# A change to a kernel

A Trainium2 kernel in raw Bass for eight cores. Each change is traced through the code before it is run; then its result is given, and at the end why.

## The kernel

This version passes the check below. Parts that the changes do not touch are left out, as marked.

~~~python
from collections import namedtuple
from contextlib import ExitStack
import numpy as np
import concourse.bass as bass
from concourse import mybir
from concourse.alu_op_type import AluOpType as ALU
F32 = mybir.dt.float32
F16 = mybir.dt.float16
BF16 = mybir.dt.bfloat16
U32 = mybir.dt.uint32
ACT = mybir.ActivationFunctionType
AX = mybir.AxisListType
CORES = 8
BATCH, SEQ, C = 4, 256, 512
P = 128
TILES = SEQ // P
CH = C // P
QT = (TILES, 1)
HEADS, HD = 32, 16
KV_HEADS = 8
GROUP = 4
PAIRS = GROUP // 2
GROUPS = HEADS // GROUP
# ... lines 24 to 27 left out
VW = 2 * HD + 1
EXPERTS = 8
# ... lines 30 to 33 left out
STEPS = 3 * CH
FIRST = 5
WHOLE = 2
XS, WS = 16.0, 128.0
OUT = 1.0 / (XS * WS)
# ... lines 39 to 41 left out
ROUTER_AT = EXPERTS
A_AT = EXPERTS + LORA
W_SMALL = A_AT + LORA * RANK
SLOTS = 6
EXTRA = 5
# ... lines 47 to 50 left out
def build(nc, a):
    ctx = ExitStack()
    with ctx:
        def sb(name, shape, dt=F32):
            return ctx.enter_context(nc.sbuf_tensor(name, shape, dt))
        def ps(name, shape, dt=F32):
            return ctx.enter_context(nc.psum_tensor(name, shape, dt))
        w_all = sb("w_all", [P, EXPERTS, 2, CH, 512], F16)
        w_o0 = sb("w_o0", [P, 2, CH, C], F16)
# ... lines 60 to 64 left out
        bias = sb("bias", [P, 2, 512], F16)
        slots = sb("slots", [P, SLOTS, SLOT])
        const = sb("const", [P, W_CONST])
        rope0 = const[:, ROPE0:COS1].rearrange("p (t n) -> p t n", t=TILES)
# ... lines 69 to 80 left out
        xn = sb("xn", [P, TILES, C])
# ... lines 82 to 91 left out
        x_nat = ffn[:].rearrange("p t n -> p (t n)").bitcast(F16).rearrange("p (i t n) -> p i t n", i=2, t=TILES)
        aT = [sb(f"aT{l}", [P, 2, CH, P * QT[l]], F16) for l in range(2)]
# ... lines 94 to 97 left out
        vs = [sb("vs0", [P, TILES, HEADS, VW], F16), sb("vs1", [P, TILES, KV_HEADS, VW], F16)]
# ... lines 99 to 104 left out
        rot, cosx = p32, p32[:, W_QKV1:2 * W_QKV1]
# ... lines 106 to 141 left out
        psO = ps("psO", [P, 512])
# ... lines 143 to 154 left out
        pieces, until = [], {}
        def block_of(e):
            return (e + LATE) % EXPERTS
        def weight(name, dst, src, at, width):
# ... lines 159 to 161 left out
            until[name] = len(pieces)
        def small_weight(name, dst, src):
            pieces.append((dst, src))
            until[name] = len(pieces)
        for part in range(3):
# ... lines 167 to 176 stand in the diff
        small_weight("b", w_b[:], a["w_b"])
        N = len(pieces)
        late = [w_o0[:].rearrange("p a c n -> p (a c n)").bitcast(F32), w_qkv1[:].rearrange("p a c n -> p (a c n)").bitcast(F32)]
# ... lines 180 to 197 left out
        def staged(i):
            again = 0 if i < SLOTS + EXTRA else (i - SLOTS - EXTRA) // SLOTS + 1
            return s[f"staged{slot_no(i)}"], 16 * (again + 1)
        split_by = [until["exp0"] + k for k in range(2 * GROUPS + 2)]
        class Pieces:
            count = WHOLE
            def until(self, up_to):
                lo, self.count = self.count, max(self.count, up_to)
                return range(lo, self.count)
        def heads(x, lo, hi):
            return x[:, lo:hi].rearrange("p (h d) -> p h d", d=HD)
# ... lines 209 to 211 left out
            return qs[0][:, t] if l == 0 else qs[1][:, 0, part // 2 * HEADS // 2:(part // 2 + 1) * HEADS // 2]
        def stacked(l, part, lo, hi):
            src = heads(rot, lo, hi)
# ... lines 215 to 221 stand in the diff
            return t + 1 if l == 0 else TILES - t
        def maxima_before(n):
# ... lines 224 to 255 stand in the diff
                        ("y", 0): 4, ("y", 1): 3, ("gate", 0): 4, ("gate", 1): 3}
        def program(job, start, run0, between, run1):
            for x in start:
                job(START_BANK.get(x, 0), *x)
# ... lines 260 to 271 left out
        def queries(x, pair):
            return qT[x.group % 2][:, pair, :] if x.layer == 0 else qT1[:, x.group, pair, :]
        def keys(x, pair):
# ... lines 275 to 320 left out
        def _(pool):
# ... lines 322 to 336 left out
            def clear(l):
                for t in range(TILES):
                    pool.memset(ks[l][:, t, :, MAXROW:FLAG], 1.0)
                    last = pool.memset(ks[l][:, t, :, FLAG + 1:BLK], 0.0)
                for t in range(QT[l]):
                    pool.memset(qs[l][:, t, :, MAXROW:FLAG], 0.0)
                    last = pool.memset(qs[l][:, t, :, FLAG + 1:BLK], 0.0)
                last.then_inc(s[f"cleared{l}"], 1)
            def clear_keys():
                pool.wait_ge(s["expert"], UNITS)
# ... lines 347 to 349 left out
            pool.memset(upper[:], XS).then_inc(s["upper"], 1)
# ... lines 351 to 353 left out
            def rms(l, t):
                pool.wait_ge(s[f"var{l}"], done(l, t))
                pool.tensor_tensor(rstd[:, t:t + 1], var_eps[:, t:t + 1], minus_half[:, t:t + 1], ALU.pow).then_inc(s[f"rstd{l}"], 1)
# ... lines 357 to 365 stand in the diff
                        m = number0(t, part)
                        lo, hi = 512 * m, 512 * (m + 1)
                    else:
                        m, lo, hi = PROJ1[t, part]
                    pool.wait_ge(s[f"qk_hi{l}"], m + 1)
                    dst, src, low = stacks(l, t, part), stacked(l, part, lo, hi), (2 if part == 1 else 1) * HD
                    pool.tensor_tensor(dst[..., low:low + HD], src, dst[..., 0:HD], ALU.subtract).then_inc(s[f"qk_lo{l}"], 1)
            def low_parts(x):
# ... lines 374 to 379 left out
                pool.tensor_tensor(low_place(x)[:, 0:w], exact_place(x)[:, 0:w], high_place(x)[:, 0:w],
                                   ALU.subtract).then_inc(s["p_lo"], 1)
            def run0(these):
                pool.wait_ge(s["gather"], 2)
# ... lines 384 to 387 left out
            def run1(these):
                for x in these:
# ... lines 390 to 396 stand in the diff
            so_far = Pieces()
            def split(up_to):
                for i in so_far.until(up_to):
                    act.wait_ge(*staged(i))
                    if i == until[f"exp{EXPERTS - 1}"]:
                        act.wait_ge(s["w_lo"], halves(SLOTS + EXTRA))
                    if i == until[f"exp{EXPERTS - LATE - 1}"]:
                        act.wait_ge(s["v_ps"], TILES)
                    dst, src = piece(i)
                    act.activation(dst[:, 0], src, ACT.Copy, scale=WS).then_inc(s["w_hi"], 1)
            def job(bank, kind, *at):
# ... lines 408 to 411 left out
                elif kind == "turn":
                    l, t = at
                    act.wait_ge(s[f"xt_ps{l}"], done(l, t))
                    if l == 0:
                        act.activation(x32T[:, :, t * P:(t + 1) * P], ps.rearrange("p (c n) -> p c n", c=CH),
                                       ACT.Copy, scale=XS * WS).then_inc(s["x_32"], 1)
                    act.activation(xT[:, 0, :, t * P:(t + 1) * P], ps.rearrange("p (c n) -> p c n", c=CH),
                                   ACT.Copy, scale=XS).then_inc(s[f"xt_hi{l}"], 1)
                elif kind == "proj":
                    l, t, part = at
                    if l == 0 and part < 2:
                        m = number0(t, part)
                        act.wait_ge(s["proj0"], m + 1)
# ... lines 425 to 427 left out
                        act.activation(dst2[:, :, 0], src2[:, :, 1], ACT.Copy, scale=rope0[:, t, 1:2])
                        act.activation(dst2[:, :, 1], src2[:, :, 0], ACT.Copy, scale=rope0[:, t, 2:3]).then_inc(s["rot"], 1)
                    elif l == 0:
# ... lines 431 to 437 stand in the diff
                    if l == 0:
                        m = number0(t, part)
                        lo, hi = 512 * m, 512 * (m + 1)
                    else:
                        m, lo, hi = PROJ1[t, part]
                    dst = stacks(l, t, part)
                    act.wait_ge(s[f"rope{l}"], m + 1)
                    act.activation(dst[..., 0:HD], stacked(l, part, lo, hi), ACT.Copy).then_inc(s[f"qk_hi{l}"], 1)
                    if l == 1:
                        j = 1 if part == 1 else 2
                        act.activation(dst[..., j * HD:(j + 1) * HD], stacked(l, part, lo, hi), ACT.Copy).then_inc(s["qk_again1"], 1)
                elif kind == "gather" and at[0] == 0:
                    act.wait_ge(s["gather"], 1)
                    for c in range(CH):
                        last = act.activation(xs[0][c][:], psBW[:, c // 2, SEQ * (c % 2):SEQ * (c % 2 + 1)], ACT.Copy)
                    last.then_inc(s["xs_hi"], 1)
                elif kind == "chosen":
# ... lines 455 to 460 stand in the diff
                    act.activation(y_split[:, 0, t, :], ffn[:, t, :], ACT.Copy, scale=OUT).then_inc(s["y_hi"], 1)
                elif kind == "choose" and at[0] == 1:
                    act.wait_ge(s["r_bias"], 1)
                    act.activation(r_exp[:], logits[1][:, 0, 0:LORA], ACT.Exp, bias=r_bias[:, 0:1]).then_inc(s["r_exp"], 1)
                elif kind == "gate":
                        t, = at
                        act.wait_ge(s["y_ps"], done(1, t))
                        act.activation(th[:, t, :], ps, ACT.Tanh, scale=0.5 * OUT).then_inc(s["th0"], 1)
                elif kind == "queries" and at[0] == 0:
                    act.wait_ge(s["queries1"], 1)
                    act.activation(qT1[:, 0:GROUPS // 2, :, :], half.rearrange("p (g j n) -> p g j n", j=PAIRS, n=P),
                                   ACT.Copy).then_inc(s["q_in"], 1)
# ... lines 473 to 483 left out
            def turned(x):
                act.wait_ge(s["t1"], x.n + 1)
                act.activation(qT[x.group % 2][:], turned_queries(x.layer), ACT.Copy)
                if x.n > 1:
                    act.wait_ge(s["st"], x.n - 1)
                dst, src = kT[x.group % 2], tT[:, K_AT:K_AT + PAIRS * SEQ].rearrange("p (j n) -> p j n", j=PAIRS)
                act.activation(dst[BLK:P, :, 1, :], src[BLK:P], ACT.Copy).then_inc(s["q_t"], 1)
# ... lines 491 to 493 left out
            def softmax(x, part):
                n, w = x.n, score_banks(x.layer)
                scale = HD ** -0.5 if x.layer == 0 else 1.0 / HD
                src = scores_place(x).rearrange("p a n -> p (a n)")
                if part == 0:
# ... lines 499 to 501 left out
                    act.activation(high_place(x), src, ACT.Exp, scale=scale).then_inc(s["p_hi"], 1)
                else:
# ... lines 504 to 507 left out
                    act.activation(exact_place(x), src, ACT.Exp, scale=scale).then_inc(s["p32"], 1)
            def chunk_hi(x):
                l, c = x.layer, x.group // 2
# ... lines 511 to 527 stand in the diff
                    softmax(these[k], 1)
                    if k == 0:
                        job(6, "chosen")
                    split(split_by[2 * k + 3])
                job(0, "split_y", 0)
                split(until["q1"])
                job(0, "split_y", 1)
                chunk_hi(these[GROUPS - 1])
            def run1(these):
                for x in beside1[0]:
# ... lines 538 to 554 left out
        def _(dve):
# ... lines 556 to 559 left out
            def split(up_to):
                for i in so_far.until(up_to):
                    dst, src = piece(i)
                    dve.wait_ge(s["w_hi"], halves(i + 1))
                    dve.scalar_tensor_tensor(out=dst[:, 1], in0=src, scalar=WS, in1=dst[:, 0],
                                             op0=ALU.mult, op1=ALU.subtract).then_inc(s["w_lo"], 1)
            def norm_stats(l, t):
                dve.bn_stats(stats[:, t, :], x0[:, t, :]).then_inc(s[f"bn{l}"], 1)
            def norm_var(l, lo, hi, count):
                dve.wait_ge(s[f"bn{l}"], count)
                for t in range(lo, hi):
                    dve.bn_aggr(mv[:, t, :], stats[:, t, :]).then_inc(s[f"mv{l}"], 1)
                dve.wait_ge(s[f"mv{l}"], count)
                dve.tensor_scalar(var_eps[:, lo:hi], mv[:, lo:hi, 1], EPS, None, ALU.add).then_inc(s[f"var{l}"], 1)
            def norm_x(l, t):
                dve.wait_ge(s[f"rstd{l}"], done(l, t))
                dve.tensor_scalar(xn[:, t, :], x0[:, t, :], mv[:, t, 0:1], rstd[:, t:t + 1],
                                  ALU.subtract, ALU.mult).then_inc(s[f"xn{l}"], 1)
# ... lines 578 to 591 left out
            def choose():
# ... lines 593 to 632 left out
            def gates():
# ... lines 634 to 646 left out
                dve.tensor_tensor(each, each, r_gate[:].unsqueeze(2).broadcast_to([P, LORA, RANK]), ALU.mult).then_inc(s["mid"], 1)
# ... lines 648 to 650 left out
                dve.tensor_tensor(mid16[:, 1, :], mid[:], mid16[:, 0, :], ALU.subtract).then_inc(s["mid_lo"], 1)
            def flags():
                dve.wait_ge(s["const"], 16)
                for l in range(2):
                    n_k = (HEADS, 2 * KV_HEADS)[l]
                    dve.tensor_copy(ks[l][:, 0, :, FLAG], shut.broadcast_to([P, n_k]))
                    dve.memset(ks[l][:, 1, :, FLAG], 0.0)
                    if l == 0:
# ... lines 659 to 664 stand in the diff
                    split(*at)
                elif kind == "flags":
                    flags()
                elif kind == "var":
                    t, = at
                    norm_var(1, t, t + 1, done(1, t))
                elif kind == "norm1":
                    norm_x(1, *at)
                elif kind == "turn":
                    l, t = at
                    tok = slice(t * P, (t + 1) * P)
                    dve.wait_ge(s[f"xt_hi{l}"], done(l, t))
# ... lines 677 to 708 left out
                elif kind == "proj":
                    l, t, part = at
                    if l == 0 and part < 2:
# ... lines 712 to 714 left out
                        dve.scalar_tensor_tensor(out=dst, in0=ps, scalar=rope0[:, t, 0:1], in1=dst,
                                                 op0=ALU.mult, op1=ALU.add).then_inc(s["rope0"], 1)
                    if l == 1:
                        n_h, half = KV_HEADS if part == 1 else HEADS // 2, HD // 2
                        w = HD * n_h
# ... lines 720 to 727 stand in the diff
                                                      sin1[:, t, lo:lo + half].unsqueeze(1).broadcast_to([P, n_h, half]), ALU.mult)
                        last_.then_inc(s["swap"], 1)
                        dve.tensor_tensor(heads(cosx, at_lo, at_hi), heads(ps, 0, w),
                                          cos1[:, t, :].unsqueeze(1).broadcast_to([P, n_h, HD]), ALU.mult).then_inc(s["cosx"], 1)
                        dve.wait_ge(s["swap"], m + 1)
# ... lines 733 to 743 stand in the diff
                    if u:
                        dve.wait_ge(s["mixed"], u)
# ... lines 746 to 748 left out
                    dst = ffn[:].rearrange("p t n -> p (t n)")[:, bass.ds(in_second(u) * (C // EXPERTS), C)] if u < EXPERTS else ffn[:, 1, :]
                    dve.scalar_tensor_tensor(out=dst, in0=ps, scalar=mine[:, u:u + 1], in1=dst,
                                             op0=ALU.mult, op1=ALU.add).then_inc(s["mixed"], 1)
                elif kind == "gate":
                    t, = at
                    dve.wait_ge(s["th0"], done(1, t))
                    dve.scalar_tensor_tensor(out=ffn[:, t, :], in0=th[:, t, :], scalar=1.0, in1=ps,
                                             op0=ALU.add, op1=ALU.mult).then_inc(s["gated0"], 1)
# ... lines 757 to 766 left out
                    dve.tensor_tensor(x0[:, t, :], x0[:, t, :], ffn[:, t, :], ALU.add).then_inc(s["resid"], 1)
# ... lines 768 to 797 left out
            def maxima(x, lo=0, hi=3):
                at, first, q = maxima_before(x.n), GROUP * x.group, qs[x.layer]
                for j in range(lo, min(hi, score_banks(x.layer))):
                    dve.wait_ge(s["s_ps"], at + j + 1)
                    if x.layer == 0 and j == 0:
                        out, src = q[:, 0, first:first + GROUP, MAXROW], psS[:, at % 2, :].rearrange("p (h k) -> p h k", h=GROUP)
                    else:
                        pair = j - (x.layer == 0)
                        out = q[:, QT[x.layer] - 1, first + PAIRS * pair:first + PAIRS * (pair + 1), MAXROW]
                        src = psS[:, (at + j) % 2, :].rearrange("p (h k) -> p h k", h=PAIRS)
                    dve.tensor_reduce(out, src, AX.X, ALU.max, negate=True).then_inc(s["s_max"], 1)
            def outputs(x):
                l, g, n = x
                w = QT[l]
                if n:
                    dve.wait_ge(s[f"attn{(n - 1) // GROUPS}"], (n - 1) % GROUPS + 1)
                dve.wait_ge(s["pv"], n + 1)
                dve.reciprocal(recip[:, 0:w], o_ps[:, 0:w, :, HD]).then_inc(s["recip"], 1)
                dve.wait_ge(s["recip"], n + 1)
                if g % 2 == 0 and g:
                    dve.wait_ge(s[f"at_ps{l}"], g // 2)
                at = GROUP * HD * (g % 2)
                dst = attn[l][:, :, at:at + GROUP * HD].rearrange("p t (h d) -> p t h d", d=HD)
                dve.tensor_tensor(dst, o_ps[:, 0:w, :, 0:HD], recip[:, 0:w].unsqueeze(3).broadcast_to([P, w, GROUP, HD]),
                                  ALU.mult).then_inc(s[f"attn{l}"], 1)
            def low_rest(x):
                lo, hi = low_share(x), 512 * score_banks(x.layer)
                dve.wait_ge(s["p32"], x.n + 1)
                dve.wait_ge(s["pv"], last_low(x))
                dve.tensor_tensor(low_place(x)[:, lo:hi], exact_place(x)[:, lo:hi], high_place(x)[:, lo:hi],
                                  ALU.subtract).then_inc(s["p_lo_rest"], 1)
            def chunk_lo(x):
                l, c = x.layer, x.group // 2
                dve.wait_ge(s[f"at_hi{l}"], c + 1)
                dve.scalar_tensor_tensor(out=aT[l][:, 1, c, :], in0=turned_chunk(l), scalar=XS, in1=aT[l][:, 0, c, :],
                                         op0=ALU.mult, op1=ALU.subtract).then_inc(s[f"at_lo{l}"], 1)
            loaded = []
            def in_second(u):
# ... lines 836 to 872 stand in the diff
                    if k + 1 < GROUPS:
                        maxima(these[k + 1])
                    if 1 < k < GROUPS:
                        outputs(these[k - 2])
# ... lines 877 to 888 left out
            dve.memset(ones[:], XS).then_inc(s["ones"], 1)
# ... lines 890 to 892 left out
            for l in range(2):
                dve.memset(vs[l][:, :, :, HD:HD + 1], 1.0)
            dve.memset(logits[1][:, :, LORA:8], NEG)
# ... lines 896 to 906 stand in the diff
            def keep_warm(out, n):
# ... lines 908 to 914 stand in the diff
                at = slice(t * P, (t + 1) * P)
                steps = [(c, i, j) for c in range(CH) for i, j in ((0, 0), (0, 1), (1, 0))]
                for c, i, j in steps[slice(*part)]:
# ... lines 918 to 927 stand in the diff
                return last_
            def unit_product(out, u):
                w = w_all[:, block_of(u)] if u < EXPERTS else w_all[:, bass.ds((loaded[0] + LATE - 1) & (EXPERTS - 1), 1)].rearrange("p e i c n -> p (e i) c n")
                at = bass.ds(((EXPERTS - loaded[0] + u) & EXPERTS) * (P // EXPERTS), P) if u < EXPERTS else slice(P, 2 * P)
                steps = [(c, i, j) for c in range(CH) for i, j in ((0, 0), (0, 1), (1, 0))]
                for c, i, j in steps:
                    last_ = pe.matmul(out, xs[i][c][:, at], w[:, j, c, :], start=(c, i, j) == steps[0], stop=(c, i, j) == steps[-1])
# ... lines 935 to 946 left out
            def turn_qk(x):
                g, n = x.group, x.n
                if g == 0:
                    pe.wait_ge(s["qk_lo0"], 2 * TILES)
                    pe.wait_ge(s["qk_again0"], 2 * TILES)
                    pe.wait_ge(s["cleared0"], 1)
                    pe.wait_ge(s["flags"], 1)
                if n > 1:
                    pe.wait_ge(s["qm_t"], n - 1)
                turn_q(x)
                for t in range(TILES):
                    for j in range(PAIRS):
                        at, h = K_AT + j * SEQ + t * P, GROUP * g + 2 * j
                        last = pe.transpose(tT[:, at:at + P], ks0[:, t, h:h + 2, :].rearrange("p h k -> p (h k)"), ident16[:])
                last.then_inc(s["t1"], 1)
            def scores(x, lo=0, hi=3):
                l, k, n = x
                used = maxima_before(n)
                if l == 0:
                    pe.wait_ge(s["k_t"], n + 1)
                elif k % (GROUPS // 2) == 0:
                    pe.wait_ge(s["q_in"], k // (GROUPS // 2) + 1)
                    pe.wait_ge(s["k_in"], 2 * (k // (GROUPS // 2) + 1))
                for i in range(lo, min(hi, score_banks(l))):
                    u = used + i
                    free(1 + u % 2)
                    if u > 1:
                        pe.wait_ge(s["s_max"], u - 1)
                    bank = psS[:, u % 2, :]
                    if l == 0 and i == 0:
                        pe.matmul(bank.rearrange("p (h k) -> p h k", h=GROUP), identb[:], mask_qk[:].unsqueeze(1).broadcast_to([P, GROUP, P]),
                                  start=True, stop=False, skip_group_check=True)
                        for j in range(PAIRS):
                            last = pe.matmul(bank[:, 2 * P * j:2 * P * (j + 1)].rearrange("p (h k) -> p h k", h=2), queries(x, j)[:, 0:P],
                                             keys(x, j)[:, :, 0:P], start=False, stop=True, skip_group_check=True)
                        last.then_inc(s["s_ps"], 1)
                    else:
                        j = i - (l == 0)
                        bank = bank.rearrange("p (h k) -> p h k", h=2)
                        pe.matmul(bank[:, :, P:SEQ], identb[:], mask_qk[:].unsqueeze(1).broadcast_to([P, 2, P]), start=True, stop=False,
                                  skip_group_check=True)
                        pe.matmul(bank, queries(x, j)[:, P * (QT[l] - 1):P * QT[l]], keys(x, j), start=False, stop=True,
                                  skip_group_check=True).then_inc(s["s_ps"], 1)
# ... lines 990 to 1044 left out
            def turn_chunk(x):
# ... lines 1046 to 1052 left out
                for t in range(QT[l]):
                    last_ = pe.transpose(turned_chunk(l)[:, t * P:(t + 1) * P], attn[l][:, t, :], ident32)
                last_.then_inc(s[f"at_ps{l}"], 1)
            def taken(kind, *at):
                if kind == "turn":
                    return s[f"xt_lo{at[0]}"], done(*at)
                if kind == "small":
                    return (s["logits0"], TILES) if at[0] == 0 else (s["mid_raw"], 1)
# ... lines 1061 to 1067 stand in the diff
                if kind in ("queries", "keys"):
                    return (s["q_in"], at[0] + 1) if kind == "queries" else (s["k_in"], 2 * (at[0] + 1))
                if kind == "out0_rest":
# ... lines 1071 to 1076 stand in the diff
                    return s[("xs_hi", "xs_lo")[at[0]]], 1
                if kind == "sel":
                    return s["mine"], 1
# ... lines 1080 to 1083 left out
                    pe.wait_ge(*held.pop(bank))
            def job(bank, kind, *at, lo=0, hi=STEPS):
                if not on_pe((kind, *at)):
# ... lines 1087 to 1095 stand in the diff
                    held[(4, 0)[at[0]]] = taken(kind, *at)
                if kind == "turn":
                    l, t = at
                    pe.wait_ge(s[f"xn{l}"], done(l, t))
                    for c in range(CH):
                        last_ = pe.transpose(ps[:, c * P:(c + 1) * P], xn[:, t, c * P:(c + 1) * P], ident32)
                    last_.then_inc(s[f"xt_ps{l}"], 1)
                elif kind == "small":
                    l, = at
                    pe.wait_ge(s["w_lo"], halves(until["small"]))
                    pe.wait_ge(s[f"xt_lo{l}"], TILES)
                    for i in range(QT[l]):
                        width = EXPERTS if l == 0 else W_SMALL - ROUTER_AT
                        last_ = product(ps[:, width * i:width * (i + 1)], xT, i + TILES - QT[l], w_small, (0, ROUTER_AT)[l])
                    last_.then_inc(s[f"small{l}"], 1)
                elif kind == "proj":
                    l, t, part = at
                    if l == 0:
                        if part:
                            for at_lo, at_hi, late_ in ((0, STEPS // 2, 1), (STEPS // 2, STEPS, 0)):
                                if lo <= at_lo and at_hi <= hi:
                                    pe.wait_ge(s["w_lo"], halves(until[f"qkv0_{part}"] - late_))
                                    if part == 1:
                                        pe.wait_ge(s["xt_lo0"], t + 1)
                                    last_ = product(ps, xT, t, w_all[:, part], 0, part=(at_lo, at_hi))
                        else:
                            last_ = whole_product(ps, t)
                        if hi == STEPS:
                            last_.then_inc(s["v_ps"] if part == 2 else s["proj0"], 1)
                    else:
                        w, row, b_at, w_at = (256, B_KV, 0, 512) if part == 1 else (256, B_Q, 128 * part, 128 * part)
                        pe.wait_ge(s["w_lo"], halves(until["kv1" if part == 1 else "q1"]))
# ... lines 1128 to 1133 stand in the diff
                    for t in range(TILES):
                        out = ps[:, EXPERTS * t:EXPERTS * (t + 1)]
                        for k in range(TILES):
# ... lines 1137 to 1140 left out
                    for k in range(TILES):
                        last_ = pe.matmul(ps[:, EXPERTS * TILES:EXPERTS * (TILES + 1)], ones[:], below[:, k, :], start=k == 0, stop=k == TILES - 1)
                    last_.then_inc(s["ranks"], 1)
                elif kind == "gather":
# ... lines 1145 to 1147 left out
                    for c in range(CH):
                        out = psBW[:, 2 * i + c // 2, SEQ * (c % 2):SEQ * (c % 2 + 1)]
                        for t in range(TILES):
                            last_ = pe.matmul(out, x_nat[:, i, t, c * P:(c + 1) * P], perm[:, t, :], start=t == 0, stop=t == TILES - 1)
                    last_.then_inc(s["gather"], 1)
                elif kind == "sel":
                    for n in range(TILES):
                        for t in range(TILES):
                            last_ = pe.matmul(ps[:, EXPERTS * n:EXPERTS * (n + 1)], perm[:, t, n * P:(n + 1) * P], chosen[:, t, :], start=t == 0, stop=t == TILES - 1)
                    last_.then_inc(s["sel"], 1)
                elif kind == "chosen":
# ... lines 1159 to 1162 left out
                    for t in range(TILES):
                        at = SEQ * TILES + t * P
                        last_ = pe.transpose(half[0:EXPERTS, at:at + P], chosen[:, t, :], ident16[:])
# ... lines 1166 to 1173 left out
                elif kind == "y":
# ... lines 1175 to 1183 left out
                    for j in range(2):
                        for n in range(TILES):
                            last_ = pe.matmul(ps, permT[:, n, at], y_split[:, j, n, :], start=False, stop=j == 1 and n == TILES - 1)
                    last_.then_inc(s["y_ps"], 1)
                elif kind == "out0":
                    t, = at
# ... lines 1190 to 1200 stand in the diff
                    hf, = at
                    pe.wait_ge(s["qk_lo1"], PROJ1[1, 2 * hf][0] + 1)
                    pe.wait_ge(s["qk_again1"], PROJ1[1, 2 * hf][0] + 1)
                    pe.wait_ge(s["cleared1"], 1)
                    for j in range(HEADS // 4):
                        h = HEADS // 2 * hf + 2 * j
                        last_ = pe.transpose(half[:, j * P:(j + 1) * P], qs[1][:, 0, h:h + 2, :].rearrange("p h k -> p (h k)"), ident16[:])
                    last_.then_inc(s["queries1"], 1)
                elif kind == "keys":
                    hf, = at
                    pe.wait_ge(s["qk_lo1"], PROJ1[0, 1][0] + 1)
                    pe.wait_ge(s["qk_again1"], PROJ1[0, 1][0] + 1)
                    for h in range(KV_HEADS // 2):
                        for t in range(TILES):
                            last_ = pe.transpose(half[:, h * SEQ + t * P:h * SEQ + (t + 1) * P],
# ... lines 1216 to 1221 left out
                elif kind == "delta":
                    pe.wait_ge(s["w_lo"], halves(N))
                    pe.wait_ge(s["s_max"], maxima_before(TILES * GROUPS))
                    pe.wait_ge(s["midT"], 1)
                    for j in range(2):
                        last_ = pe.matmul(ps, midT[0:(P, P // 2)[j], :], w_b[0:(P, P // 2)[j], j, :], start=j == 0, stop=j == 1)
                    last_.then_inc(s["delta"], 1)
                elif kind == "out1":
                    pe.wait_ge(s["w_lo"], halves(until["o1"]))
                    pe.wait_ge(s["at_lo1"], hi // 3)
                    last_ = product(ps, aT[1], 0, w_o1, 0, start=False, part=(lo, hi))
                    if hi == STEPS:
# ... lines 1234 to 1250 stand in the diff
                        pe.wait_ge(s["k_t"], k + 2)
                    turn_q(these[k]).then_inc(s["t2"], 1)
                    if k + 1 < GROUPS:
                        scores(these[k + 1], 0, 2)
                    if k + 2 < GROUPS:
                        turn_qk(these[k + 2])
                    if k > 2 and k % 2 == 1:
                        turn_chunk(these[k - 2])
                    scores_t(these[k])
                    if k + 1 < GROUPS:
# ... lines 1261 to 1272 stand in the diff
                pe.wait_ge(s["at_lo0"], CH)
                scores(these[0])
                for x in beside1[0]:
# ... lines 1276 to 1312 left out
def kernel(**inputs):
# ... lines 1314 to 1318 left out
    def chunks(w):
# ... lines 1320 to 1323 left out
    bias = np.zeros((P, 512), np.float32)
    bias[B_EXP:B_EXP + EXPERTS] = v["L0_ffn_expert_b"]
    bias[B_O] = v["L1_attn_b_dense"]
    bias[B_Q] = v["L1_attn_b_qkv"][order][:512]
# ... lines 1328 to 1362 left out
~~~

## The check

Each version is built for the chip and then run in the instruction-level simulator with its race detector on. The run must end, and the outputs must be finite and agree with the reference within bounds. A version can fail by a data race, a semaphore race, a deadlock, NaN or inf, wrong values, a read of memory that it has not written, or a refusal by the build. The simulator fills memory that was never written with NaN and refuses most reads of bytes that still belong to an earlier tile.

## Change 1, to the kernel above

~~~diff
--- before.py
+++ after.py
@@ -167,10 +167,10 @@
             weight(f"qkv0_{part}", w_all[:, part], a["w_qkv0"][part], 0, 512)
             if part == 0:
                 small_weight("small", w_small[:], a["w_small"])
-        small_weight("bias", bias[:], a["bias"])
         for e in range(EXPERTS):
             weight(f"exp{e}", w_all[:, block_of(e)], a["w_exp"][e], 0, 512)
         weight("o0", w_o0, a["w_o0"], 0, C)
+        small_weight("bias", bias[:], a["bias"])
         weight("kv1", w_qkv1, a["w_kv1"], 512, 256)
         weight("q1", w_qkv1, a["w_q1"], 0, 512)
         weight("o1", w_o1, a["w_o1"], 0, C)
@@ -215,7 +215,7 @@
             return src.unsqueeze(2).broadcast_to([P, KV_HEADS, 2, HD]) if l == 1 and part == 1 else src
         def turns(l):
             return [Turn(l, g, GROUPS * l + g) for g in range(GROUPS)]
-        PROJ1 = {(1, 0): (0, 0, 256), (1, 1): (1, 512, 640), (0, 1): (2, 640, 768), (1, 2): (3, 256, 512)}
+        PROJ1 = {(1, 0): (0, 0, 256), (1, 1): (1, 512, 640), (1, 2): (2, 256, 512), (0, 1): (3, 640, 768)}
         def number0(t, part):
             return TILES * part + t
         def done(l, t):
@@ -224,32 +224,34 @@
             return 3 * min(n, GROUPS) + 2 * max(n - GROUPS, 0)
         def score_banks(l):
             return 3 if l == 0 else 2
-        start_pe = [("turn", 0, 0), ("turn", 0, 1), ("keep_warm", 2), ("proj", 0, 0, 0), ("proj", 0, 1, 0), ("small", 0), ("proj", 0, 0, 1), ("ranks",), ("proj", 0, 1, 1),
-                    ("proj", 0, 0, 2)]
-        start_act = [("turn", 0, 0), ("turn", 0, 1), ("weights", 4), ("proj", 0, 0, 0), ("weights", 5), ("proj", 0, 1, 0), ("weights", 7), ("proj", 0, 0, 1),
-                     ("stack", 0, 0, 0), ("stack", 0, 1, 0), ("proj", 0, 1, 1), ("stack", 0, 0, 1), ("stack", 0, 1, 1), ("proj", 0, 0, 2), ("weights", 8)]
-        start_dve = [("turn", 0, 0), ("flags",), ("turn", 0, 1), ("natural",), ("weights", 4), ("proj", 0, 0, 0), ("weights", 5), ("proj", 0, 1, 0), ("small", 0), ("choose", 0),
-                     ("weights", 7), ("proj", 0, 0, 1), ("ranks",), ("again", 0, 0), ("again", 1, 0), ("proj", 0, 1, 1), ("again", 0, 1), ("again", 1, 1), ("proj", 0, 0, 2), ("weights", 8)]
-        start_pool = [("natural",), ("stack", 0, 0, 0), ("stack", 0, 1, 0), ("stack", 0, 0, 1), ("stack", 0, 1, 1)]
-        between_pe = [("out0_rest", 1), ("y", 0), ("out0", 0), ("out0_rest", 0), ("turn", 1, 1), ("keep_warm", 4), ("proj", 1, 1, 0), ("turn", 1, 0), ("proj", 1, 1, 1),
-                      ("proj", 1, 0, 1), ("queries", 0), ("proj", 1, 1, 2), ("keys", 0), ("small", 1)]
-        between_act = [("gate", 1), ("gate", 0), ("turn", 1, 1), ("high", until["o1"] - 1), ("turn", 1, 0), ("stack", 1, 1, 0), ("proj", 1, 1, 1), ("proj", 1, 0, 1),
-                       ("stack", 1, 1, 1), ("stack", 1, 0, 1), ("queries", 0), ("proj", 1, 1, 2), ("keys", 0), ("stack", 1, 1, 2), ("high", N)]
-        between_dve = [("gate", 1), ("weigh", 1), ("resid", 1), ("var", 1), ("norm1", 1), ("gate", 0), ("weigh", 0), ("turn", 1, 1), ("resid", 0), ("var", 0), ("norm1", 0),
-                       ("proj", 1, 1, 0), ("turn", 1, 0), ("proj", 1, 1, 1), ("proj", 1, 0, 1), ("proj", 1, 1, 2), ("keys", 0), ("small", 1)]
-        between_pool = [("var", 1), ("var", 0), ("stack", 1, 1, 0), ("stack", 1, 1, 1), ("stack", 1, 0, 1), ("stack", 1, 1, 2)]
+        start_pe = [("turn", 0, 0), ("keep_warm", 2), ("queries0", 0), ("turn", 0, 1), ("queries0", 1), ("proj", 0, 1, 0), ("small", 0), ("proj", 0, 0, 1),
+                    ("proj", 0, 1, 1), ("ranks",), ("proj", 0, 0, 2)]
+        start_act = [("turn", 0, 0), ("turn", 0, 1), ("weights", 4), ("natural",), ("proj", 0, 0, 0), ("weights", 5), ("stack", 0, 0, 0), ("proj", 0, 1, 0), ("weights", 7),
+                     ("stack", 0, 1, 0), ("proj", 0, 0, 1), ("stack", 0, 0, 1), ("proj", 0, 1, 1), ("stack", 0, 1, 1), ("proj", 0, 0, 2), ("weights", 8)]
+        start_dve = [("turn", 0, 0), ("flags",), ("turn", 0, 1), ("weights", 4), ("proj", 0, 0, 0), ("natural",), ("weights", 5), ("again", 0, 0), ("proj", 0, 1, 0),
+                     ("small", 0), ("choose", 0), ("weights", 6), ("proj", 0, 0, 1), ("weights", 7), ("again", 1, 0), ("proj", 0, 1, 1), ("ranks",),
+                     ("again", 0, 1), ("again", 1, 1), ("proj", 0, 0, 2), ("weights", 8)]
+        start_pool = [("stack", 0, 0, 0), ("stack", 0, 1, 0), ("stack", 0, 0, 1), ("stack", 0, 1, 1)]
+        between_pe = [("out0_rest", 1), ("y", 0), ("out0_rest", 0), ("turn", 1, 1), ("keep_warm", 4), ("proj", 1, 1, 0), ("proj", 1, 1, 1), ("turn", 1, 0),
+                      ("proj", 1, 1, 2), ("proj", 1, 0, 1), ("queries", 0), ("keys", 0), ("small", 1)]
+        between_act = [("gate", 1), ("gate", 0), ("turn", 1, 1), ("high", until["o1"] - 1), ("stack", 1, 1, 0), ("turn", 1, 0), ("stack", 1, 1, 1), ("proj", 1, 1, 1),
+                       ("stack", 1, 1, 2), ("stack", 1, 0, 1), ("proj", 1, 0, 1), ("queries", 0), ("keys", 0), ("high", N)]
+        between_dve = [("gate", 1), ("weigh", 1), ("resid", 1), ("var", 1), ("gate", 0), ("norm1", 1), ("weights", until["q1"]), ("turn", 1, 1), ("weigh", 0), ("resid", 0), ("var", 0),
+                       ("proj", 1, 1, 0), ("norm1", 0), ("proj", 1, 1, 1), ("turn", 1, 0), ("proj", 1, 1, 2), ("late_values", 1), ("proj", 1, 0, 1), ("late_values", 0), ("keys", 0), ("small", 1)]
+        between_pool = [("clear", 1), ("var", 1), ("var", 0), ("stack", 1, 1, 0), ("stack", 1, 1, 1), ("stack", 1, 1, 2), ("stack", 1, 0, 1)]
         beside1 = {0: [(6, "keys", 1), (0, "queries", 1)], 2: [(0, "choose", 1)], GROUPS - 2: [(0, "gates"), (0, "weights", until["o1"])], GROUPS - 1: [(0, "weights", N)],
                    GROUPS: [(3, "mid"), (1, "delta")]}
         end = [(2, "out1"), (2, "add")]
         bank_of = [psW, psS[:, 0, :], psS[:, 1, :], psB[:, 0, :], psB[:, 1, :], psB[:, 2, :], psO[:], psT[:]]
-        OFF_PE = ("gates", "add", "weights", "choose", "split_y")
+        OFF_PE = ("gates", "add", "weights", "choose", "split_y", "late_values")
         def on_pe(x):
             return x[0] not in OFF_PE
         def out0_bank(t):
             return (2, 1)[t]
         def y_bank(t):
             return (4, 3)[t]
-        START_BANK = {("turn", 0, 0): 0, ("turn", 0, 1): 1, ("proj", 0, 0, 0): 2, ("proj", 0, 1, 0): 4, ("small", 0): 3, ("proj", 0, 0, 1): 5, ("proj", 0, 1, 1): 6,
+        OUT0_FIRST = (STEPS // 2, STEPS - 3)
+        START_BANK = {("queries0", 0): 2, ("queries0", 1): 2, ("turn", 0, 0): 0, ("turn", 0, 1): 1, ("proj", 0, 0, 0): 2, ("proj", 0, 1, 0): 4, ("small", 0): 3, ("proj", 0, 0, 1): 5, ("proj", 0, 1, 1): 6,
                       ("ranks",): 2, ("proj", 0, 0, 2): 1, ("keep_warm", 2): 6}
         BETWEEN_BANK = {("turn", 1, 1): 5, ("keep_warm", 4): 0, ("proj", 1, 1, 0): 6, ("turn", 1, 0): 0, ("proj", 1, 1, 1): 1, ("proj", 1, 0, 1): 2, ("queries", 0): 5,
                         ("proj", 1, 1, 2): 6, ("keys", 0): 0, ("small", 1): 5, ("out0", 0): 2, ("out0", 1): 1, ("out0_rest", 0): 2, ("out0_rest", 1): 1,
@@ -357,9 +359,8 @@
             def job(_, kind, *at):
                 if kind == "var":
                     rms(1, *at)
-                elif kind == "natural":
-                    pool.wait_ge(s["xn0"], TILES)
-                    pool.tensor_scalar(x_nat[:, 0], xn[:], XS, None, ALU.mult).then_inc(s["nat_hi"], 1)
+                elif kind == "clear":
+                    clear(*at)
                 elif kind == "stack":
                     l, t, part = at
                     if l == 0:
@@ -390,7 +391,6 @@
                     low_parts(x)
             for t in range(TILES):
                 rms(0, t)
-            clear(1)
             program(job, start_pool, run0, between_pool, run1)
         @block.scalar
         def _(act):
@@ -431,7 +431,7 @@
                         act.wait_ge(s["v_ps"], t + 1)
                         act.activation(vs[0][:, t, :, 0:HD], heads(ps, 0, 512), ACT.Copy, scale=OUT).then_inc(s["v_hi0"], 1)
                     elif part == 1:
-                        act.wait_ge(s["proj1"], PROJ1[t, part][0] + 1)
+                        act.wait_ge(s["cosx"], PROJ1[t, part][0] + 1)
                         act.activation(vs[1][:, t, :, 0:HD], heads(ps, 128, 256), ACT.Copy, scale=OUT).then_inc(s["v_hi1"], 1)
                 elif kind == "stack":
                     l, t, part = at
@@ -455,6 +455,9 @@
                     act.wait_ge(s["chosen_T"], 1)
                     act.activation(permT[:], half[:, 0:TILES * SEQ].rearrange("p (t n) -> p t n", t=TILES), ACT.Copy, scale=XS * WS).then_inc(s["permT"], 1)
                     act.activation(chosenT[:], half[0:EXPERTS, TILES * SEQ:(TILES + 1) * SEQ], ACT.Copy, scale=XS).then_inc(s["chosenT"], 1)
+                elif kind == "natural":
+                    act.wait_ge(s["xn0"], TILES)
+                    act.activation(x_nat[:, 0], xn[:], ACT.Copy, scale=XS).then_inc(s["nat_hi"], 1)
                 elif kind == "split_y":
                     t, = at
                     act.wait_ge(s["mixed"], UNITS - 1 + t)
@@ -511,17 +514,16 @@
                 act.wait_ge(s[f"at_ps{l}"], c + 1)
                 act.activation(aT[l][:, 0, c, :], turned_chunk(l), ACT.Copy, scale=XS).then_inc(s[f"at_hi{l}"], 1)
             def run0(these):
+                turned(these[0])
                 job(3, "gather", 0)
-                turned(these[0])
-                split(split_by[0] - 1)
                 turned(these[1])
                 job(6, "proj", 0, 1, 2)
-                split(split_by[0])
                 for k in range(GROUPS):
                     with_maxima(these[k])
-                    split(split_by[2 * k + 2])
+                    split(split_by[2 * k + 1])
                     if k + 2 < GROUPS:
                         turned(these[k + 2])
+                    split(split_by[2 * k + 2])
                     if k > 2 and k % 2 == 1:
                         chunk_hi(these[k - 2])
                     softmax(these[k], 0)
@@ -659,6 +661,10 @@
                         dve.memset(qs[l][:, 0, :, FLAG], 0.0)
                     last_ = dve.memset(qs[l][:, QT[l] - 1, :, FLAG], BIG)
                 last_.then_inc(s["flags"], 1)
+            def late_values(l, t, ps, lo, hi):
+                dve.wait_ge(s[f"v_hi{l}"], done(l, t))
+                dve.scalar_tensor_tensor(out=vs[l][:, t, :, HD + 1:VW], in0=heads(ps, lo, hi), scalar=OUT,
+                                         in1=vs[l][:, t, :, 0:HD], op0=ALU.mult, op1=ALU.subtract).then_inc(s[f"v_lo{l}"], 1)
             def job(bank, kind, *at):
                 ps = bank_of[bank]
                 if kind == "weights":
@@ -720,8 +726,6 @@
                         m, at_lo, at_hi = PROJ1[t, part]
                         dst = heads(rot, at_lo, at_hi)
                         dve.wait_ge(s["proj1"], m + 1)
-                        if part == 1:
-                            dve.wait_ge(s["v_hi1"], done(1, t))
                         for lo in (0, half):
                             hi = half - lo
                             last_ = dve.tensor_tensor(dst[:, :, lo:lo + half], heads(ps, 0, w)[:, :, hi:hi + half],
@@ -733,11 +737,11 @@
                         dve.wait_ge(s["cosx"], m + 1)
                         dve.tensor_tensor(rot[:, at_lo:at_hi], cosx[:, at_lo:at_hi], rot[:, at_lo:at_hi],
                                           ALU.add).then_inc(s["rope1"], 1)
-                    if part == (2, 1)[l]:
-                        lo, hi = (0, 512) if l == 0 else (128, 256)
-                        dve.wait_ge(s[f"v_hi{l}"], done(l, t))
-                        dve.scalar_tensor_tensor(out=vs[l][:, t, :, HD + 1:VW], in0=heads(ps, lo, hi), scalar=OUT,
-                                                 in1=vs[l][:, t, :, 0:HD], op0=ALU.mult, op1=ALU.subtract).then_inc(s[f"v_lo{l}"], 1)
+                    if l == 0 and part == 2:
+                        late_values(0, t, ps, 0, 512)
+                elif kind == "late_values":
+                    t, = at
+                    late_values(1, t, bank_of[BETWEEN_BANK["proj", 1, t, 1]], 128, 256)
                 elif kind == "expert":
                     u, = at
                     dve.wait_ge(s["expert"], u + 1)
@@ -836,37 +840,40 @@
                 return (EXPERTS - loaded[0] + u) & EXPERTS
             def run0(these):
                 job(2, "sel")
-                job(5, "gather", 1)
                 k_turned(these[0])
                 maxima(these[0], 0, 2)
+                maxima(these[0], 2, 3)
                 k_turned(these[1])
-                job(6, "proj", 0, 1, 2)
-                maxima(these[0], 2, 3)
-                split(split_by[0])
+                job(5, "gather", 1)
                 dve.wait_ge(s["first"], 1)
                 loaded.append(dve.value_load(first[0:1, 0:1], min_val=1, max_val=EXPERTS))
                 for k in range(GROUPS):
                     if k + 1 < GROUPS:
                         maxima(these[k + 1], 0, 2)
-                    split(split_by[2 * k + 1])
+                    else:
+                        chunk_lo(these[k - 2])
+                    split(split_by[2 * k + (k > 0)])
                     if k + 1 < GROUPS:
                         maxima(these[k + 1], 2, 3)
-                    if k > 2 and k % 2 == 1:
+                    if k > 2 and k % 2 == 1 and k + 1 < GROUPS:
                         chunk_lo(these[k - 2])
                     if k + 2 < GROUPS:
                         k_turned(these[k + 2])
-                    split(split_by[2 * k + 2])
+                    if k == 0:
+                        job(6, "proj", 0, 1, 2)
+                    split(split_by[2 * k + 2 - (k == 0)])
+                    if k + 1 == GROUPS:
+                        split(until["kv1"])
                     job(0, "expert", k)
                     if k:
                         outputs(these[k - 1])
                 low_rest(these[GROUPS - 1])
                 job(0, "split_y", 0)
+                job(7, "expert", EXPERTS)
+                outputs(these[GROUPS - 1])
+                job(0, "split_y", 1)
+                chunk_lo(these[GROUPS - 1])
                 split(until["q1"] - 1)
-                job(7, "expert", EXPERTS)
-                job(0, "split_y", 1)
-                outputs(these[GROUPS - 1])
-                split(until["q1"])
-                chunk_lo(these[GROUPS - 1])
             def run1(these):
                 maxima(these[0])
                 for k in range(GROUPS + 1):
@@ -896,11 +903,14 @@
             dve.wait_ge(s["ident"], 3)
             dve.tensor_copy(ident16[:], ident32)
             dve.tensor_copy(identb[:], ident32).then_inc(s["made"], 1)
-            for t in range(TILES):
-                dve.wait_ge(s[f"x_in{t}"], 16)
-                norm_stats(0, t)
-                norm_var(0, t, t + 1, t + 1)
-                norm_x(0, t)
+            dve.wait_ge(s["x_in0"], 16)
+            norm_stats(0, 0)
+            norm_var(0, 0, 1, 1)
+            dve.wait_ge(s["x_in1"], 16)
+            norm_stats(0, 1)
+            norm_x(0, 0)
+            norm_var(0, 1, 2, 2)
+            norm_x(0, 1)
             program(job, start_dve, run0, between_dve, run1)
         @block.tensor
         def _(pe):
@@ -908,7 +918,7 @@
                 for _ in range(n):
                     pe.matmul(out, ones[:], ones[:].unsqueeze(1).broadcast_to([P, GROUP, P]), start=True, stop=True)
             pe.wait_ge(s["ones"], 1)
-            keep_warm(psO[:], 10)
+            keep_warm(psO[:], 12)
             pe.wait_ge(s["made"], 1)
             pe.wait_ge(s["masks"], 5)
             def product(out, lhs, t, w, lo, start=True, part=(0, STEPS)):
@@ -918,10 +928,10 @@
                     last_ = pe.matmul(out, lhs[:, i, c, at], w[:, j, c, lo:lo + out.shape[1]], start=start and (c, i, j) == steps[0],
                                       stop=(c, i, j) == steps[-1])
                 return last_
-            def whole_product(out, t):
+            def whole_product(out, t, chunks=(0, CH)):
                 pe.wait_ge(s["x_32"], t + 1)
                 at = slice(t * P, (t + 1) * P)
-                for c in range(CH):
+                for c in range(*chunks):
                     if c % 2 == 0:
                         pe.wait_ge(*staged(c // 2))
                     last_ = pe.matmul(out, x32T[:, c, at], piece(c // 2)[1][:, c % 2, :], start=c == 0, stop=c == CH - 1)
@@ -1061,7 +1071,7 @@
                 if kind == "proj":
                     l, t, part = at
                     if l == 1:
-                        return s["rope1"], PROJ1[t, part][0] + 1
+                        return (s["v_lo1"], done(1, t)) if part == 1 else (s["rope1"], PROJ1[t, part][0] + 1)
                     return (s["v_lo0"], t + 1) if part == 2 else (s["rope0"], number0(t, part) + 1)
                 if kind == "expert":
                     return s["mixed"], at[0] + 1
@@ -1071,6 +1081,8 @@
                     return s["weighed0"], done(1, at[0])
                 if kind == "y":
                     return s["gated0"], done(1, at[0])
+                if kind == "queries0":
+                    return s["rope0"], 1
                 if kind == "ranks":
                     return s["perm"], 1
                 if kind == "gather":
@@ -1087,9 +1099,9 @@
                     return
                 ps = bank_of[bank]
                 half = ps.bitcast(F16)
-                if lo == 0 and kind != "out0_rest":
+                if lo == 0 and kind != "out0_rest" and (kind, *at) != ("queries0", 1):
                     free(bank)
-                if hi == STEPS and kind not in ("out0", "keep_warm"):
+                if hi == STEPS and kind not in ("out0", "keep_warm") and (kind, *at) != ("queries0", 0):
                     held[bank] = taken(kind, *at)
                 if kind == "gather":
                     free((4, 0)[at[0]])
@@ -1128,6 +1140,11 @@
                         pe.wait_ge(s["xt_lo1"], done(1, t))
                         add_row(ps[:, 0:w], row, b_at)
                         product(ps[:, 0:w], xT, t, w_qkv1, w_at, start=False).then_inc(s["proj1"], 1)
+                elif kind == "queries0":
+                    h, = at
+                    last_ = whole_product(ps, 0, (h * CH // 2, (h + 1) * CH // 2))
+                    if h:
+                        last_.then_inc(s["proj0"], 1)
                 elif kind == "ranks":
                     pe.wait_ge(s["chosen"], 1)
                     pe.wait_ge(s["upper"], 2)
@@ -1190,11 +1207,11 @@
                     pe.wait_ge(s["w_lo"], halves(until["o0"]))
                     pe.wait_ge(s["at_lo0"], CH - 1)
                     pe.wait_ge(s["s_max"], maxima_before(GROUPS))
-                    product(ps, aT[0], t, w_o0, 0, part=(0, STEPS - 3))
+                    product(ps, aT[0], t, w_o0, 0, part=(0, OUT0_FIRST[t]))
                 elif kind == "out0_rest":
                     t, = at
                     pe.wait_ge(s["at_lo0"], CH)
-                    product(ps, aT[0], t, w_o0, 0, part=(STEPS - 3, STEPS)).then_inc(s["out0"], 1)
+                    product(ps, aT[0], t, w_o0, 0, part=(OUT0_FIRST[t], STEPS)).then_inc(s["out0"], 1)
                 elif kind == "keep_warm":
                     keep_warm(ps, *at)
                 elif kind == "queries":
@@ -1234,17 +1251,17 @@
                         last_.then_inc(s["out1"], 1)
             loaded = []
             def run0(these):
+                job(6, "proj", 0, 1, 2, hi=STEPS // 2)
+                turn_qk(these[0])
                 job(2, "sel")
                 job(3, "gather", 0)
                 job(5, "gather", 1)
                 pe.wait_ge(s["first"], 1)
                 loaded.append(pe.value_load(first[0:1, 0:1], min_val=1, max_val=EXPERTS))
-                turn_qk(these[0])
-                job(6, "proj", 0, 1, 2, hi=STEPS // 2)
                 scores(these[0], 0, 2)
                 turn_qk(these[1])
+                scores(these[0], 2, 3)
                 job(6, "proj", 0, 1, 2, lo=STEPS // 2)
-                scores(these[0], 2, 3)
                 for k in range(GROUPS):
                     pe.wait_ge(s["s_max"], maxima_before(k + 1))
                     if k + 1 < GROUPS:
@@ -1261,12 +1278,14 @@
                         scores(these[k + 1], 2, 3)
                     if k == 0:
                         job(6, "chosen")
+                    if k + 1 == GROUPS:
+                        job(out0_bank(1), "out0", 1)
                     job(0, "expert", k)
                     if k:
                         values(these[k - 1])
                 job(7, "expert", EXPERTS)
                 values(these[GROUPS - 1])
-                job(out0_bank(1), "out0", 1)
+                job(out0_bank(0), "out0", 0)
                 turn_chunk(these[GROUPS - 1])
                 job(y_bank(1), "y", 1)
             def run1(these):
~~~

### Trace

1. The diff by hunk.
- Pieces: `bias` goes from before `exp0` to after `o0`. This shifts every `until[...]` between the two.
- `PROJ1`: (1,2) gets number 2 and (0,1) gets number 3.
- Job lists: new `queries0`, `late_values` and `clear`. `natural` (high) goes from Pool to ACT. `OUT0_FIRST` = (6, 9).
- Pool: `natural` and the early `clear(1)` leave.
- ACT: layer-1 values wait on `cosx`; `natural` is added; `run0` is reordered, with `split(split_by[2*k+1])` added.
- DVE: `late_values` is factored out; its `v_hi1` wait moves into it. `run0` is reordered, with `split(until["kv1"])` at the last k. The norm preamble is interleaved.
- PE: 12 warm matmuls; chunked `whole_product`; `taken` for layer-1 values and for `queries0`; `out0` parts; `run0` reordered.

2. Piece numbers. `whole_product` reads `piece(c // 2)` for c 0..3, so a 512-wide weight is two pieces. `weight` itself is partly left out, but `until[f"qkv0_{part}"] - late_`, paired with half of the steps, agrees.
- Pieces 0–1 are qkv0_0, 2 is small, 3–4 are qkv0_1 and 5–6 are qkv0_2.
- Before: bias 7, exp0 8–9, exp7 ends at 24, o0 at 26, and kv1 starts at index 26.
- After: exp0 7–8 (`until` 9), exp7 until 23, o0 until 25, bias until 26. kv1 starts at index 26 again, and `until["kv1"]` is at least 27 whether kv1 is one piece or two.

3. What does the shift do to `split_by`? It is `[until["exp0"] + k for k in range(2 * GROUPS + 2)]`, 18 entries with GROUPS = 8. Before, it ran 10..27. After, it runs 9..26. The last entry, `split_by[17]`, used to reach past index 26, the first piece of kv1. Now it stops at 26, the end of bias. Any consumer that counts on kv1 being split inside the loop has to be looked at.

4. Staging. The first SLOTS + EXTRA = 11 pieces have places of their own. `late` lends w_o0 (8192 bytes per partition) and w_qkv1 (12288 bytes), which is five areas of 4096 bytes, and a two-chunk 512-wide F32 piece is 4096 bytes. Pieces 6..10 are now all full-width and fit. The overwrite of w_o0 at index 23 is still held by `act.wait_ge(s["w_lo"], halves(SLOTS + EXTRA))`, since `until["exp7"]` follows the shift.

5. `queries0`. PE runs chunks 0–1 into bank 2, then `turn` (0,1) into bank 1, then chunks 2–3. `start=c == 0` occurs only in the first half and the banks differ, so the group stays intact. The increment is on h = 1 only, giving proj0 = 1, which is what ACT's `proj` (0,0,0) needs with m = 0. `held[2]` is set at h = 1 to rope0 ≥ 1, and `ranks` frees it. This closes.

6. ACT `natural` waits `xn0` ≥ 2. DVE gives both in its preamble: norm_x(0,0) waits rstd0 ≥ 1, and norm_x(0,1) follows norm_var(0,1,2,2). Pool's `rms` needs var0 1 and then 2, in that order. No cycle there.

7. Layer-1 values. The DVE order (1,1,0), (1,1,1), (1,1,2), (1,0,1) matches the new numbers 0, 1, 2, 3. ACT waits cosx ≥ 2 and cosx ≥ 4, so its PSUM read follows both DVE reads of that bank. `late_values` waits v_hi1, so DVE comes back only after ACT. PE's reuse now waits v_lo1. The bank is ordered in both directions.

8. The DVE tail of `run0`, k = 7. `chunk_lo(these[5])` runs, then `split(split_by[15])` = 24. Next, `split(split_by[2*k + 2 - (k == 0)])` = `split_by[16]` = 25. Then `split(until["kv1"])` covers index 25 (bias) and index 26 (kv1), and only after that comes `job(0, "expert", 7)`. In `split`, each piece i is preceded by `dve.wait_ge(s["w_hi"], halves(i + 1))`. For index 26 the wait is met only once ACT has produced the high part of kv1. Does ACT do so independently of expert 7?

9. ACT at k = 7: `split(split_by[15])` to 24, `split(split_by[16])` to 25, the softmax halves, then `split(split_by[2*k+3])` = `split_by[17]` = 26. Indices up to 25 are done, so bias is the last. Next on ACT is `job(0, "split_y", 0)`, and only then `split(until["q1"])`, where index 26 gets its `w_hi`.

10. What does `split_y` 0 wait for? `act.wait_ge(s["mixed"], UNITS - 1 + t)` with t = 0. UNITS is in a line left out, so it is recovered from use: the units are experts u = 0..7 plus `job(7, "expert", EXPERTS)`, and `clear_keys` waits expert ≥ UNITS. For `first` = 8, `in_second(7)` = (8 − 8 + 7) & 8 = 0, so unit 7 writes `ffn[:, 0]`, and unit 8 writes `ffn[:, 1]`. The read of `ffn[:, 0]` therefore needs mixed ≥ 8, and UNITS is 9. The eighth increment of `mixed` is the DVE instruction of `job(0, "expert", 7)`.

11. The ring is closed. DVE stands at the `w_hi` wait for kv1's first piece, ahead of expert 7. ACT gives that increment only after `split_y` 0, which waits on mixed = 8. That increment is DVE's expert 7, behind the waiting DVE instruction. The Trainium skill's page on PSUM says the ScalarE and VectorE queues are strict FIFO, so neither can pass its wait. The printed job code shows no other producer of `w_hi`: ACT's `split` holds the visible increment, and the ACT "high" jobs stand in `between_act`, later still.

12. Could the old code have had this ring? There `split_by[17]` was 27, so ACT split index 26 before `split_y` 0, and DVE split beyond o0 only after expert 7 and `split_y` 0. Neither half of the ring existed. If kv1 is two pieces, DVE needs index 27 as well, which makes it worse.

13. Does anything earlier stop the run? PE's first half of `proj` (0,1,2) waits w_lo for 6, which DVE gave in `start_dve`. PE `scores(0, 2, 3)` needs the first maximum, which DVE does before `gather` 1. At k = 0, DVE's `proj` (0,1,2) needs v_hi0, and ACT gives it before its loop. PE `out0` 1 at k = 7 waits w_lo for o0 (25) and at_lo0 ≥ 3, both done by DVE before the stalled split. No earlier fault shows. Bias itself has its low half on DVE before expert 7, so `y` would follow it if the run went that far; the first matmul's own wait in `y` is left out.

14. Weighing: the ring of steps 8–11 has no dependence on timing and is met on every schedule, in the last trip of `run0`. The reordered PSUM accesses looked ordered. The forecast is that ACT and DVE wait on each other for ever, and the run stops as a deadlock.

Verdict before the run: it deadlocks (chance of passing: 4 in 100).

### Result

The version deadlocked.

~~~text
DeadlockException: Deadlock detected!
simulate(): machine quiescent with 24 timeline(s) still parked — deadlock:
  core 0 I-117: parked on SemWait { wait: SyncWait { sync_type: semaphore, id: 170, ant_name: Some("s_final"), wait_mode: sem_ge_imm, wait_value: Some(1), wait_reg: None }, receive_overhead_ns: 0 }
  core 0 I-195: parked on SemWait { wait: SyncWait { sync_type: semaphore, id: 185, ant_name: Some("s_var1"), wait_mode: sem_ge_imm, wait_value: Some(1), wait_reg: None }, receive_overhead_ns: 35 }
  core 0 I-2303: parked on SemWait { wait: SyncWait { sync_type: semaphore, id: 151, ant_name: Some("s_p_lo_rest"), wait_mode: sem_ge_imm, wait_value: Some(1), wait_reg: None }, receive_overhead_ns: 12 }
  core 0 I-418: parked on SemWait { wait: SyncWait { sync_type: semaphore, id: 135, ant_name: Some("s_mixed"), wait_mode: sem_ge_imm, wait_value: Some(8), wait_reg: None }, receive_overhead_ns: 8 }
[cut]
~~~

## Trying a fix

Steps 8 to 11 found this ring: the message's core 0 I-418, parked on s_mixed at 8, is ACT in split_y 0, while DVE waits ahead of expert 7. The repair can give kv1's w_hi first; doing so on ACT keeps DVE's early split.

~~~diff
--- before.py
+++ after.py
@@ -532,4 +532,5 @@
                         job(6, "chosen")
                     split(split_by[2 * k + 3])
+                split(until["kv1"])
                 job(0, "split_y", 0)
                 split(until["q1"])
~~~

ACT already reaches split_y 0, so the inserted split is reached as well and gives every w_hi that DVE awaits for kv1, whether it is one piece or two. The staging slots of indices 26 and 27 held pieces 20 and 21, whose low halves DVE has finished. Counts keep piece order. The remaining risk is a second fault in the reordered layer-1 lists, which the deadlock hid; their numbers and bank waits appear to close. Chance of passing: 85 in 100.

The patched version passed the check.

The pass confirms that the ring was the fault and that no second one lay behind it in this check; the patched version was not run on a chip. The patch cures the fault and gives up only that `split_y` 0 on ACT no longer precedes kv1's high halves. By the code, DVE's `split(until["kv1"])` could instead follow expert 7; that was not run. The forecast's pieces 20 and 21 rest on the left-out `slot_no`.

## Why change 1 failed

The rule that decides: in-order queues cannot pass a wait, so a producer must reach an index before any wait of its own that depends on the consumer's later work. The waits are printed in ACT's `split_y` job, on `mixed`, and in DVE's `split`, on `w_hi`; the queue order comes from the Trainium skill's PSUM page. Before the change, `split_by[17]` = 27 took ACT past kv1's first index in time, and DVE asked for it only after expert 7. A chip, not run, would hang too: both waits are the kernel's own semaphores.

The trace in hindsight. The forecast before the first run was right, and steps 8 to 11 decided it. Recounting gives `split_by[15]`, `[16]` and `[17]` as 24, 25 and 26 after the change, as those steps have them.

Step 10 inferred `UNITS` = 9 from use, its line being left out. The message's `wait_value: Some(8)` for `s_mixed` agrees with it. No printed line of the message shows DVE's own wait; the part shown is cut, and that half of the ring comes from the code. The parked wait on `s_p_lo_rest` at 1 agrees with it, since DVE's `low_rest` stands behind the loop of `run0`. Step 2 left open whether kv1 is one piece or two; the ring closes either way, and the patched version covers both, since its bound is `until["kv1"]`. Step 4's 12288 bytes for `w_qkv1` rest on a shape not printed, and steps 2 and 4 on the left-out body of `weight`.

To carry over. When a change reorders a numbered list of work that two engines consume, or moves where one of them waits for an entry, recompute every bound derived from it on both engines. Then check that the producer reaches each index before any wait that depends on work behind the consumer's wait for that index.
